# A change to a kernel

A Trainium2 kernel in raw Bass. Each change is traced through the code before it is run; then its result is given, and at the end why.

## The inputs

The reference program's inputs, by name, type and shape:

~~~text
x: float32 [8, 128, 512]
itok_B_2_6: int32 [8]
L0_cond_W_gate: float32 [1376, 512]
L0_cond_W_up: float32 [1376, 512]
L0_cond_W_down: float32 [512, 1376]
L0_cond_A_gate: float32 [1, 16, 16, 512]
L0_cond_B_gate: float32 [1, 16, 1376, 16]
L0_cond_A_up: float32 [1, 16, 16, 512]
L0_cond_B_up: float32 [1, 16, 1376, 16]
L0_cond_A_down: float32 [1, 16, 16, 1376]
L0_cond_B_down: float32 [1, 16, 512, 16]
L0_ffn_ln_w: float32 [512]
L0_ffn_gate_w: float32 [1792, 512]
L0_ffn_up_w: float32 [1792, 512]
L0_ffn_down_w: float32 [512, 1792]
~~~

## The kernel

This version passes the check below. Parts that the changes do not touch are left out, as marked.

~~~python
from contextlib import ExitStack
import concourse.bass as bass
from concourse import mybir
TOK, H, R, RANK, B = 1024, 512, 16, 16, 8
P = 128
KT = H // P
FC, FF = 11, 14
CH = 512
CR = 1376 - (FC - 1) * P
NC, NF = FC - 1, FF
G1, G2 = NC, NC + NF
S1, S2 = G1 - 2, G2 - 2
KS = 96
# ... lines 14 to 18 left out
KF = FF // 2
# ... lines 20 to 25 left out
PASSES = ((0, 0), (0, 1), (1, 0))
RING_C = (XT1, XT2, X22, XT3, XT4)
RING_F = (X11, XT1, XT2, X21, X22, XT3, XT4)
def build(nc, xT_in, idx_in, wsh_in, w0_in, wgu_in, wd_in, vs_in, vj_in, agu_in, bgu_in, ad_in, bd_in, lnw_in, out):
# ... lines 30 to 33 left out
    with ctx:
        def sb(name, shape, dt, where=ctx):
            return where.enter_context(nc.sbuf_tensor(name, shape, dt))
        def sem(name):
            return ctx.enter_context(nc.semaphore(name))
# ... lines 39 to 41 left out
        mask = sb("mask", [P, CH], f32)
        lnw = sb("lnw", [P, KT], f32)
        stat = sb("stat", [P, 2], f32)
        eps = sb("eps", [P, 1], f32)
        idx = sb("idx", [1, B], i32)
        xs = sb("xs", [P, 7, 2, 2, CH], f32r)
# ... lines 48 to 52 left out
        with ExitStack() as way:
            sb("skip_t", [P, 2, CH], f32, way)
            rt = sb("rt", [P, 2, CH], f32, way)
        with ExitStack() as way:
            xres = sb("xres", [P, 4, CH], f32, way)
        with ExitStack() as way:
            wsh_lo = sb("short_w_lo", [P, KT * 2 * 2 * P], f32r, way)
        mu = sb("mu", [P, 2, 2, CH], f32)
# ... lines 61 to 63 left out
        with ExitStack() as way:
# ... lines 65 to 67 left out
            tgu = sb("tgu", [P, 2, 2, CH], f32r, way)
            tneg = sb("tneg", [P, 2, CH], f32r, way)
# ... lines 70 to 79 left out
        with ExitStack() as way:
            sb("skip_0c", [P, TOK], f32, way)
            xa0 = sb("xa0", [P, KT, CH], f32, way)
            xa1 = sb("xa1", [P, KT, CH], f32, way)
            sb("skip_5", [P, TOK], f32, way)
            xsum_c = sb("xsum_c", [P, 4, 2, CH], f32, way)
# ... lines 86 to 88 left out
            agu_raw = sb("agu_raw", [P, B, 2, KT, RANK], f32, way)
        with ExitStack() as way:
            sb("skip_0", [P, 2, TOK], f32, way)
            xsum_f = sb("xsum_f", [P, 4, 2, CH], f32, way)
            sb("skip_6", [P, 3, TOK], f32, way)
            nx1 = sb("nx1", [P, KT, CH], f32, way)
            nx0 = sb("nx0", [P, KT, CH], f32, way)
            sqr = sb("sqr", [P, 2, CH], f32, way)
        with ExitStack() as way:
            sb("skip_11", [P, 11, TOK], f32, way)
            ad_raw = sb("ad_raw", [P, B, FC * RANK], f32, way)
        act = sb("act", [P, FF, TOK], f32)
        bank = [ctx.enter_context(nc.psum_tensor(f"bank{i}", [P, CH], f32)) for i in range(8)]
        A_BANK, B_BANK, G_BANK = [bank[0], bank[1]], [bank[2], bank[4]], [bank[5], bank[6]]
        L_BANK = bank[7]
        SHORT_BANK = [[bank[0], bank[5]], [bank[3], bank[1]]]
        UNIT_BANK = [(bank[3], bank[1]), (bank[6], bank[4]), (bank[2], bank[7]), (bank[6], bank[4])]
        Y_BANK = [[bank[0], bank[1], bank[2], bank[3]], [bank[4], bank[5], bank[6], bank[7]]]
# ... lines 107 to 112 stand in the diff
            "p (k g m) -> p k g m", g=2, k=KT)
        w0_flat = ws[:, 1, :, :, :].rearrange("p c s m -> p (c s m)")[:, 0:6 * 4 * P].rearrange("p (k s x) -> p k s x", k=3, s=2)
        w0_raw = wraw[:, :, :, :].rearrange("p a b n -> p (a b n)").rearrange("p (k x) -> p k x", k=KT)
        wsh = [part.rearrange("p (k g q m) -> p k g q m", k=KT, g=2, q=2)
               for part in (xs[:, XT3, :, :, :].rearrange("p s k n -> p (s k n)"), wsh_lo[:, :])]
        wsh_w = [part.rearrange("p k g q m -> p (k g) q m")[:, :, :, 0:CR] for part in wsh]
        raw_kg = wsh_raw.rearrange("p k g m -> p (k g) m").unsqueeze(2).to_broadcast([P, 2 * KT, 2, CR])
        def w0(s, k):
            return w0_flat[:, k, s, :] if k < 3 else w0_3[:, s, :]
        def w0_tile(s, k, g, i):
            return w0(s, k)[:, (2 * g + i) * P:(2 * g + i + 1) * P]
        def lora_a(s, b):
            at = CR + RANK * (b % 2)
            return wsh[s][:, :, :, b % 4 // 2, at:at + RANK].rearrange("p k g r -> p g k r")
        w10 = [[wdc[:, FC - 1, s, :] for s in range(2)]] + [[w10_more[:, i, s, :] for s in range(2)] for i in range(3)]
        vraw = wdr[:, :, :].rearrange("p a n -> p (a n)").rearrange("p (c m) -> p c m", m=256)
        jraw = wraw[:, :, :, :].rearrange("p a b n -> p (a b) n")
# ... lines 130 to 134 left out
        def act_at(f, t):
            return act[:, f, t * CH:(t + 1) * CH]
# ... lines 137 to 139 left out
        def slot_f(u, part):
            s = u % 14
            return xs[:, RING_F[s // 2], part, s % 2, :]
        DOWN = (("11", None, 0, DA_BANK), ("nt1", 3, None, DG_BANK), ("nt2", 1, None, DB_BANK), ("22", 2, None, DG_BANK),
                ("t3", 0, None, DB_BANK), ("21", None, 1, DA_BANK), ("t4", None, 2, DB_BANK))
        def down_op(i):
            name, k = DOWN[i // KF][0], i % KF
            return act_at(k + KF if name in ("21", "22") else k, 0 if name in ("11", "t3", "21") else 1)
        def down_w(i, part):
            form, j = DOWN[i // KF][1:3]
            return vs[:, i % KF, form, part, :] if j is None else ws[:, j % 2, i % KF, part, :]
        def xres_0(h):
            return act_at(KF + h, 1)
# ... lines 153 to 163 left out
        def a_bank(g):
            return (bank[7], bank[3])[g % 2] if g in (S1 + 2, S1 + 3) else A_BANK[g % 2]
# ... lines 166 to 170 left out
        s_idx, s_lnw, s_lnws, s_mask, s_warm = sem("idx_loaded"), sem("lnw_loaded"), sem("lnw_scaled"), sem("mask_made"), sem("warm_made")
# ... lines 172 to 174 left out
        s_x0_ld, s_x1_ld = [sem(f"x_half_0_loaded_{k}") for k in range(KT)], [sem(f"x_half_1_loaded_{k}") for k in range(2)]
        s_w0_ld, s_wsh_ld = [sem(f"first_w_loaded_{k}") for k in range(KT)], sem("short_w_loaded")
# ... lines 177 to 185 left out
        s_wsh_hi, s_wsh_lo, s_short = sem("short_w_hi"), sem("short_w_lo"), sem("short_projected")
# ... lines 187 to 208 left out
        s_ug, s_uu, s_us, s_um = sem("unit_gate"), sem("unit_up"), sem("unit_silu"), sem("unit_act")
        s_z, s_pre, s_res = sem("last_product"), sem("residual_with_copy"), sem("residual_added")
# ... lines 211 to 218 left out
        def _(sp):
# ... lines 220 to 243 left out
            for k in range(KT):
                sp.dma_start(xa0[:, k, :], xT_in[0, :, k, :]).then_inc(s_x0_ld[k], 16)
                sp.dma_start(w0_raw[:, k], w0_in[k]).then_inc(s_w0_ld[k], 16)
            sp.wait_ge(s_idx, 16)
            which = []
            for t in range(2):
                for b in range(4 * t, 4 * t + 4):
                    which.append(sp.value_load(idx[0:1, b:b + 1], min_val=0, max_val=R - 1))
                    sp.dma_start(agu_raw[:, b], agu_in[ds(which[b], 1)].rearrange(
                        "o p (g k r) -> (o p) g k r", g=2, k=KT)).then_inc(s_agu_ld[t], 16)
# ... lines 254 to 300 left out
            for j in range(3):
# ... lines 302 to 307 left out
                if j == 0:
                    sp.wait_ge(s_c22f, S2 // 2)
                    sp.wait_ge(s_c12f, S2 // 2)
                    for h in range(4):
                        sp.dma_start(xres[:, h, :], xT_in[1, :, h, :]).then_inc(s_xr_ld[h], 16)
# ... lines 313 to 315 left out
            for h in range(4):
                sp.dma_start(xres_0(h), xT_in[0, :, h, :]).then_inc(s_x0r_ld[h], 16)
            for h in range(4):
                sp.wait_ge(s_res, h + 1)
                sp.dma_start(out[1, :, h, :], xres[:, h, :]).then_inc(s_out[h], 16)
            for h in range(3):
                sp.wait_ge(s_res, h + 5)
                sp.dma_start(out[0, :, h, :], xres_0(h)).then_inc(s_out[h], 16)
            sp.wait_ge(s_res, 8)
            sp.dma_start(out[0, :, 3, 0:256], xres_0(3)[:, 0:256]).then_inc(s_out[3], 16)
# ... lines 326 to 329 left out
        def _(pool):
# ... lines 331 to 340 left out
            nc.gpsimd.memset(v32(tgu[KS:P, :, :, :]), 0.0).then_inc(s_pad, 1)
            nc.gpsimd.memset(v32(stk0[KS:P, :, :]), 0.0).then_inc(s_pad, 1)
            nc.gpsimd.memset(v32(stk1[KS:P, :, :]), 0.0).then_inc(s_pad, 1)
            nc.gpsimd.memset(v32(tneg[KS:P, :, :]), 0.0).then_inc(s_pad, 1)
# ... lines 345 to 347 left out
        def _(a):
# ... lines 349 to 365 left out
            def ca(j):
                a.wait_ge(s_q1, j + 1)
                if j >= 2:
                    a.wait_ge(s_c21[j % 2], j // 2)
                if j == 0:
                    a.wait_ge(s_us, 3)
                elif j == 1:
                    a.wait_ge(s_um, 4)
                elif j in (S1, S1 + 1):
                    a.wait_ge(s_ev, 3 if j == S1 else 5)
                elif j in (S1 + 2, S1 + 3):
                    a.wait_ge(s_save, j - S1 - 1)
                copy(B_BANK[j % 2][:, :], sqr[:, j % 2, :] if j in (S1 + 2, S1 + 3) else A_BANK[j % 2][:, :]).then_inc(s_ca, 1)
# ... lines 379 to 382 left out
            def cm(j):
                a.wait_ge(s_g, j + 1)
                if j == 0:
                    a.wait_ge(s_um, 3)
# ... lines 387 to 407 left out
                elif j >= 2:
                    a.wait_ge(s_c12f, j // 2)
                copy(mu[:, j % 2, 1, :], B_BANK[j % 2][:, :]).then_inc(s_cu, 1)
            def silu(out_ap, in_ap, scale=1.0):
                return nc.scalar.activation(out_ap, in_ap, ACT.Silu, scale=scale)
            def c11(j):
                a.wait_ge(s_q2, j + 1)
                silu(act_at(tiles_of(j)[0], 0), a_bank(j)[:, :]).then_inc(s_c11[0], 1)
            def c21(j):
                a.wait_ge(s_p4, j + 1)
                silu(act_at(tiles_of(j)[1], 0), B_BANK[0][:, :], -1.0).then_inc(s_c21[0], 1)
            def c12(j):
                a.wait_ge(s_c12, j + 1)
                part = act_at(tiles_of(j)[0], 1)
                silu(part, part).then_inc(s_s12, 1)
            def c22(j):
                part = act_at(tiles_of(j)[1], 1)
# ... lines 425 to 430 stand in the diff
                    a.wait_ge(s_raw_ld[c % 2], 16 * B * ((c + 1) // 2))
                    if c == 2:
# ... lines 433 to 440 stand in the diff
            def unit_silu(n):
                a.wait_ge(s_ug, n + 1)
                silu(unit_act(n), UNIT_BANK[n][0][:, :]).then_inc(s_us, 1)
            def t_hi(t):
                a.wait_ge(s_tm, 2 * t + 2)
                flat = tgu[:, t, :, :].rearrange("p g n -> p (g n)")
                raw = traw[32 * t:32 * t + 32, :, :].rearrange("p a n -> p (a n)")
                copy(flat[0:32, :], raw).then_inc(s_thi, 1)
                copy(flat[32:64, :], raw).then_inc(s_thi, 1)
            def t_neg():
                a.wait_ge(s_tlo, 1)
                copy(tneg[0:KS, :, :], v32(tgu[0:KS, 0, :, :]), -1.0).then_inc(s_tneg, 1)
            def short_silu(t):
                a.wait_ge(s_shl, t + 1)
                silu(act_at(10, t)[0:CR, :], SHORT_BANK[t][0][0:CR, :]).then_inc(s_shs, 1)
            def hi_wd(n):
                a.wait_ge(s_wd_ld[n % 2], 16 * (n // 2 + 1))
# ... lines 458 to 473 left out
            def act_c_ready(eng, u):
# ... lines 475 to 478 left out
                elif n < 2:
                    eng.wait_ge(s_um, 1 + 2 * t + n)
# ... lines 481 to 494 left out
            def hi_down(i):
                name, k = DOWN[i // KF][0], i % KF
# ... lines 497 to 504 left out
                copy(slot_f(i, 0), down_op(i)).then_inc(s_ahi, 1)
            def copy_q1():
                a.wait_ge(s_use, product_end(0))
                for i in range(2):
                    copy(DB_BANK[i][:, :], DA_BANK[i][:, :]).then_inc(s_dca, 1)
# ... lines 510 to 514 left out
            def copy_u2():
                a.wait_ge(s_use, product_end(2))
                a.wait_ge(s_vlo, KF)
                for i in range(2):
                    copy(du2[:, i, :], DB_BANK[i][:, :]).then_inc(s_dcu, 1)
# ... lines 520 to 530 left out
            def place_td(t):
                a.wait_ge(s_t, t + 1)
                for b in range(4):
                    first = t * CH + b * P
# ... lines 535 to 552 left out
                nc.scalar.activation(to, nx[t][:, h, :], ACT.Square).then_inc(s_sq, 1)
            def sum_hi(t):
                a.wait_ge(s_acc, 3 + 2 * t)
                copy(square_at(t, 0, 0), sqr[:, 0, :]).then_inc(s_sqhi, 1)
            def square_hi():
                a.wait_ge(s_ev, 8)
                nc.scalar.activation(square_at(1, 1, 0), nx1[:, 3, :], ACT.Square).then_inc(s_sqhi, 1)
            def rsqrt(t):
                a.wait_ge(s_nm, 1 + 2 * t)
                if t == 0:
                    a.wait_ge(s_warm, 3)
                    a.wait_ge(s_w10lo, 4)
                else:
                    a.wait_ge(s_nx, 4)
                nc.scalar.activation(rt[:, 1, :], N_BANK[t][:, :], ACT.Abs_reciprocal_sqrt, bias=eps[:, 0:1], scale=1.0 / H
                                     ).then_inc(s_rs, 1)
            def hi_x(ph, c, raw):
# ... lines 570 to 578 stand in the diff
                    copy(w0(0, k), w0_raw[:, k]).then_inc(s_w0hi, 1)
                a.wait_ge(s_x0_ld[k], 16)
# ... lines 581 to 587 stand in the diff
            for q in range(2):
                copy(wsh_w[0][:, :, q, :], raw_kg[:, :, q, :]).then_inc(s_wsh_hi, 1)
            a.wait_ge(s_agu_ld[0], 16 * 4)
            for b in range(4):
                hi_agu(b)
            a.wait_ge(s_x1_ld[0], 16)
            hi_x(0, X12, xa1[:, 0:2, :])
            a.wait_ge(s_x1_ld[1], 16)
            hi_x(0, X22, xa1[:, 2:4, :])
            stack_hi(0, 0)
            a.wait_ge(s_xsum[0], 1)
# ... lines 599 to 605 stand in the diff
            a.wait_ge(s_xsum[0], 2)
            hi_x(0, T_SLOT[1], xsum_c[:, 1])
            unit_silu(0)
            unit_silu(1)
            short_silu(0)
            a.wait_ge(s_raw0_ld[1], 16 * 4)
            stack_rows(0, 1, slice(0, 32))
# ... lines 613 to 619 stand in the diff
            stack_hi(1, 1)
            t_neg()
            unit_silu(2)
            unit_silu(3)
            short_silu(1)
            def last_block():
                a.wait_ge(s_xsum[0], 4)
# ... lines 627 to 633 stand in the diff
                    cm(j)
                    hi_down(1)
                    c21(j - 1)
                    c12(j - 1)
                elif j % 2 == 1:
                    c22(j - 1)
                    cm(j)
                    c12(j - 1)
                    c21(j - 1)
                else:
                    cm(j)
                if w_next(j) < last:
                    hi_a(w_of(w_next(j)))
                cu(j)
                if w_next(j) < last:
                    hi_b(w_of(w_next(j)))
                if S1 + 2 < j < S2 - 1 and j % 2 == 1:
                    hi_v((j - S1) // 2 - 1)
                if j % 2 == 0 and j != S1 + 2:
                    c11(j)
                if j == 0:
                    last_block()
                if j < S1 - 1:
# ... lines 657 to 663 stand in the diff
            for n in range(FC - 1):
                hi_wd(n)
                hi_ac(n)
                if n == 0:
                    cl(S1 - 1)
                elif n in (5, 7):
                    hi_a(G1 + (n - 5) // 2)
                elif n in (6, 8):
                    hi_b(G1 + (n - 6) // 2)
            for t in range(2):
                place_td(t)
            for v in range(4):
                hi_w10(v)
            hi_ac(10)
            for u in range(11, 18):
                hi_ac(u)
            nc.scalar.preload_act_table(ACT.Abs_reciprocal_sqrt)
# ... lines 681 to 705 left out
            ca(S1)
            rsqrt(1)
            ca(S1 + 1)
# ... lines 709 to 750 left out
            a.wait_ge(s_res, 9)
            nc.scalar.dma_start(out[0, :, 3, 256:CH], xres_0(3)[:, 256:CH]).then_inc(s_out[3], 16)
        @block.vector
        def _(v):
            def sub(out_ap, raw, part):
                return nc.vector.tensor_tensor(out_ap, raw, v32(part), ALU.subtract)
# ... lines 757 to 797 left out
            def c22_sum(j):
# ... lines 799 to 801 left out
                if j < S1:
                    v.wait_ge(s_cl, j + 1)
                    nc.vector.tensor_tensor(to, m5, B_BANK[j % 2][:, :], ALU.subtract).then_inc(s_b22, 1)
# ... lines 805 to 817 left out
                nc.vector.tensor_tensor(part, part, a_bank(j)[:, :], ALU.mult).then_inc(s_c11[1], 1)
            def c21(j):
                v.wait_ge(s_p4, j + 1)
                v.wait_ge(s_c21[0], j // 2 + 1)
                part = act_at(tiles_of(j)[1], 0)
                nc.vector.scalar_tensor_tensor(part, B_BANK[1][:, :], -1.0, part, ALU.mult, ALU.mult
                                               ).then_inc(s_c21[1], 1)
            def lo_x(ph, value, out_ap, raw, part):
                v.wait_ge(s_xhi[ph], value)
                sub(out_ap, raw, part).then_inc(s_xlo[ph], 1)
            def stack_lo(c, t):
                v.wait_ge(s_stkhi, 4 * c + 2 * t + 2)
                part = (slice(2 * t, 2 * t + 2), slice(0, CHUNK[c]))
                sub(stk[c % 2][32:64, part[0], part[1]], raw[c % 2][0:32, part[0], part[1]],
                    stk[c % 2][0:32, part[0], part[1]]).then_inc(s_stklo, 1)
            def unit_mul(n):
                v.wait_ge(s_us, n + 1)
# ... lines 835 to 843 stand in the diff
            def t_lo(t):
                v.wait_ge(s_thi, 2 * t + 2)
                v.wait_ge(s_tm, 2 * t + 2)
                flat = tgu[:, t, :, :].rearrange("p g n -> p (g n)")
                sub(flat[64:KS, :], traw[32 * t:32 * t + 32, :, :].rearrange("p a n -> p (a n)"), flat[32 * t:32 * t + 32, :]).then_inc(s_tlo, 1)
            def short_act(t):
                v.wait_ge(s_shs, t + 1)
                part = act_at(10, t)[0:CR, :]
                nc.vector.tensor_tensor(part, part, SHORT_BANK[t][1][0:CR, :], ALU.mult).then_inc(s_shm, 1)
            def lo_wd(n):
                v.wait_ge(s_wdhi, n + 1)
                sub(wdc[:, n, 1, :], wdr[:, n % 2, :], wdc[:, n, 0, :]).then_inc(s_wdlo, 1)
            def sums_v(k):
                v.wait_ge(s_v_ld, 16 * (k + 1))
                for q, (to, more) in enumerate(((3, 0), (0, 1), (1, 3), (2, 1))):
                    if q >= 1:
                        v.wait_ge(s_vsum, 4 * k + q)
# ... lines 861 to 870 left out
            def down_sum(name, k):
                b11, t, b21, b22 = act_at(k, 0), act_at(k, 1), act_at(k + KF, 0), act_at(k + KF, 1)
                if name == "nt1":
                    v.wait_ge(s_c11[1], S1 // 2 + k + 1)
                    v.wait_ge(s_c12f, S1 // 2 + k + 1)
                    ins = nc.vector.tensor_tensor(t, b11, t, ALU.subtract)
                elif name == "nt2":
# ... lines 878 to 880 left out
                    ins = nc.vector.scalar_tensor_tensor(t, t, -1.0, b22, ALU.mult, ALU.subtract)
                elif name == "t3":
# ... lines 883 to 885 left out
                    ins = nc.vector.scalar_tensor_tensor(b11, t, -1.0, b11, ALU.mult, ALU.subtract)
                else:
# ... lines 888 to 890 left out
                    ins = nc.vector.scalar_tensor_tensor(t, t, -1.0, b21, ALU.mult, ALU.subtract)
                ins.then_inc(s_dsum, 1)
            def lo_down(i):
                name, k = DOWN[i // KF][0], i % KF
# ... lines 895 to 897 left out
                sub(slot_f(i, 1), down_op(i), slot_f(i, 0)).then_inc(s_alo, 1)
# ... lines 899 to 951 left out
            def x_sum(ph, i):
                x0, x1, s = (xa0, xa1, xsum_c) if ph == 0 else (nx0, nx1, xsum_f)
                if i == 0:
                    nc.vector.tensor_tensor(s[:, 0], x0[:, 0:2, :], x1[:, 0:2, :], ALU.subtract).then_inc(s_xsum[ph], 1)
                else:
                    v.wait_ge(s_xsum[ph], min(i, 2))
                    half = (x1[:, 2:4, :], x0[:, 0:2, :], x0[:, 2:4, :])[i - 1]
                    nc.vector.scalar_tensor_tensor(s[:, i], s[:, min(i - 1, 1)], -1.0, half, ALU.mult, ALU.subtract
# ... lines 960 to 968 left out
            for g in range(2):
                cols = slice(256 * g, 256 * g + 256)
                v.wait_ge(s_w0_ld[0], 16)
                nc.vector.tensor_copy(w0(0, 0)[:, cols], w0_raw[:, 0, cols]).then_inc(s_w0hi0, 1)
            for g in range(2):
                cols = slice(256 * g, 256 * g + 256)
                v.wait_ge(s_w0hi0, g + 1)
                sub(w0(1, 0)[:, cols], w0_raw[:, 0, cols], w0(0, 0)[:, cols]).then_inc(s_w0lo, 1)
            for k in range(KT):
# ... lines 978 to 990 left out
            nc.vector.tensor_copy(mask[96:P, 256:CH], mask[32:64, 256:CH]).then_inc(s_maskr, 1)
# ... lines 992 to 1113 left out
            lo_t(1, 0)
            c11(S1 + 1)
            x_sum(1, 2)
            lo_t(1, 1)
            lo_t(1, 2)
            x_sum(1, 3)
            c12(S1)
            c12_begin(S1 + 1)
            lo_t(1, 3)
            c22_sum(S1)
            c22_sum(S1 + 1)
            c12_end(S1 + 1)
            c11(S1 + 3)
            for j in range(S1 + 2, S2):
                group(j, S1, S2)
            c22_sum(S2 - 1)
            def with_copy(h, ready, kept, op):
# ... lines 1131 to 1137 stand in the diff
                    v.wait_ge(s_z, h - 1)
                if second:
# ... lines 1140 to 1147 stand in the diff
                    for h in range(4):
                        with_copy(h, *((s_dcu, du2, ALU.add) if h < 2 else (s_dcm, dm5, ALU.subtract)))
                elif i % KF == 0 and p == 5:
                    for h in range(2):
                        residual(h, 3, DG_BANK, ALU.add, False)
                elif i % KF == 0 and p == 6:
                    for h in range(2, 4):
                        residual(h, 4, DB_BANK, ALU.subtract, False)
                if p in (2, 4, 6) and k == 0:
                    down_sum(("nt2", "t3", "t4")[p // 2 - 1], 0)
                if p in J_AT:
                    lo_j(KF * J_AT.index(p) + k)
                if p in (2, 4, 6) and k + 1 < KF:
                    down_sum(("nt2", "t3", "t4")[p // 2 - 1], k + 1)
                lo_down(i)
                if i == 3:
                    c22_act(S2 - 1)
                elif i == 4:
                    c21(S2 - 1)
                elif i == 5:
                    lo_v(KF - 2)
                elif i == KF - 1:
                    down_sum("nt1", KF - 1)
                elif i == 2 * KF - 1:
                    sums_v(KF - 1)
                    lo_v(KF - 1)
# ... lines 1174 to 1181 stand in the diff
            def product(z, j, w, c, start, ks=range(2)):
                for k in ks:
                    for s, r in PASSES:
                        ins = mm(z[:, :], w_slot(j)[:, w, s, k * P:(k + 1) * P], xs[:, c, r, k, :],
                                 start=(start and k == 0 and s == 0 and r == 0), stop=(k == 1 and s == 1),
                                 skip_group_check=True)
                return ins
            def lora(z, c, cols, g, t, neg=False, alone=False):
                t_op = tneg[:, g, :] if neg else tgu[:, t, g, :]
                m = cols.stop - cols.start
                for q in range(2):
                    half = slice(256 * q, 256 * q + 256)
                    ins = mm(z[0:m, half], stk[c % 2][:, 2 * t + q, cols], t_op[:, half],
                             start=(alone and q == 0), stop=(q == 1), skip_group_check=True)
                return ins
            def group_lora(z, j, i, t, neg=False, alone=False):
                first = 256 * (j % 2) + P * i
                return lora(z, 1 + j // 2, slice(first, first + P), j % 2, t, neg, alone)
            def q1(j):
# ... lines 1201 to 1215 left out
                if j == S1 + 1:
                    sum_squares(1, 0)
                    product(a_bank(j), j, W11, X11, True, range(1))
                    sum_squares(1, 1)
                    product(a_bank(j), j, W11, X11, True, range(1, 2)).then_inc(s_q1, 1)
                else:
                    product(a_bank(j), j, W11, X11, True).then_inc(s_q1, 1)
            def g_prod(j):
                pe.wait_ge(s_wblo, w_of(j) - 1)
                if j in (0, S1):
                    pe.wait_ge(s_xlo[j // S1], (XC, XF)[j // S1]["t1"])
                if j == 0:
                    pe.wait_ge(s_shm, 1)
                elif j == 1:
                    pe.wait_ge(s_us, 4)
                elif j in (S1, S1 + 1):
                    pe.wait_ge(s_c11[j - S1], S1 // 2 + 1)
                if j >= 2:
                    pe.wait_ge(s_c12, j - 1)
                product(g_bank(j), j, WS1, XT1, True).then_inc(s_g, 1)
            def p4(j):
                pe.wait_ge(s_b22, j + 1)
                if j in (0, S1):
                    pe.wait_ge(s_xlo[j // S1], (XC, XF)[j // S1]["t4"])
                ins = product(B_BANK[j % 2], j, W22, XT4, False)
                if j < S1:
                    ins = group_lora(B_BANK[j % 2], j, 1, 0, neg=True)
                ins.then_inc(s_p4, 1)
            def p6(j):
                pe.wait_ge(s_ca, j + 1)
                if j in (0, S1):
                    pe.wait_ge(s_xlo[j // S1], (XC, XF)[j // S1]["t2"])
                product(B_BANK[j % 2], j, WS2, XT2, False).then_inc(s_p6, 1)
            def q2(j):
# ... lines 1250 to 1253 left out
                ins = product(a_bank(j), j, W12, X21, False)
                if j >= S1:
                    ins.then_inc(s_q2, 1)
            def p3(j):
# ... lines 1258 to 1260 left out
                else:
                    pe.wait_ge(s_cm, j + 1)
                ins = product(G_BANK[j % 2], j, WS4, X22, j in (S1, S1 + 1))
                if j >= S1:
                    ins.then_inc(s_p3, 1)
            def group_loras(j):
                pe.wait_ge(s_stklo, 2 * (1 + j // 2) + 2)
                group_lora(A_BANK[j % 2], j, 0, 0).then_inc(s_q2, 1)
                group_lora(G_BANK[j % 2], j, 0, 1).then_inc(s_p3, 1)
                if j == 0:
                    pe.wait_ge(s_tneg, 1)
                group_lora(L_BANK, j, 1, 1).then_inc(s_l22, 1)
            def p7(j):
                pe.wait_ge(s_cu, j + 1)
                if j in (0, S1):
                    pe.wait_ge(s_xlo[j // S1], (XC, XF)[j // S1]["t3"])
                product(B_BANK[j % 2], j, WS3, XT3, False).then_inc(s_p7, 1)
# ... lines 1278 to 1290 stand in the diff
                if j not in (S1 + 2, S1 + 3):
                    q2(j)
                p3(j)
                if j < S1:
                    group_loras(j)
                p7(j)
            def x_op(k, t, part):
                return xs[:, ((X11, X12), (X21, X22))[k // 2][t], part, k % 2, :]
            def unit_lora(n, g):
                i, t = UNITS[n]
                first = 256 + 256 * g + P * i
                return lora(UNIT_BANK[n][g], 0, slice(first, first + P), g, t)
            pe.wait_ge(s_warm, 1)
            for i in range(WARM):
                mm(B_BANK[i % 2][:, :].rearrange("p (k n) -> p k n", k=KT), ones[:, :],
                   ones[:, :].unsqueeze(1).to_broadcast([P, KT, P]), start=True, stop=True)
            for i in range(WARM_HALF):
                mm(B_BANK[i % 2][:, 0:256].rearrange("p (k n) -> p k n", k=2), ones[:, :],
                   ones[:, :].unsqueeze(1).to_broadcast([P, 2, P]), start=True, stop=True)
            def first_units():
                for k in range(KT):
                    if k >= 1:
                        pe.wait_ge(s_w0hi, k)
                    pe.wait_ge(s_xhi[0], k + 1)
                    for s, r in ((0, 0), (1, 0), (0, 1)):
                        if r == 1:
                            pe.wait_ge(s_xlo[0], k + 1)
                        for g in range(2):
                            if k == 0 and r == 0:
                                pe.wait_ge((s_w0hi0, s_w0lo)[s], g + 1)
                            elif s == 1 and g == 0:
                                pe.wait_ge(s_w0lo, k + 2)
                            for i in range(2):
                                mm(UNIT_BANK[i][g][:, :], w0_tile(s, k, g, i), x_op(k, 0, r),
                                   start=(k == 0 and s == 0 and r == 0), stop=(k == KT - 1 and r == 1), skip_group_check=True)
            def conv_0(n, g):
                for k in range(KT):
                    if k % 2 == 0:
                        pe.wait_ge(s_xlo[0], XC["12"] + k // 2)
                    for s, r in PASSES:
# ... lines 1331 to 1347 stand in the diff
                for n in range(2 * t, 2 * t + 2):
                    unit_lora(n, 0).then_inc(s_ug, 1)
                    unit_lora(n, 1).then_inc(s_uu, 1)
                for g in range(2):
                    ins = lora(SHORT_BANK[t][g], 0, slice(g * P, g * P + P), g, t)
                ins.then_inc(s_shl, 1)
            first_units()
            pe.wait_ge(s_wsh_lo, 2)
            pe.wait_ge(s_agu_lo, 4)
            short(0)
            conv_0(2, 0)
            conv_0(2, 1)
            pe.wait_ge(s_pad, 4)
            first_loras(0)
            pe.wait_ge(s_agu_lo, B)
            short(1)
            pe.wait_ge(s_us, 2)
            pe.wait_ge(s_um, 2)
# ... lines 1366 to 1370 left out
            def down(z, wd, x, h, start):
                for s, r in PASSES:
                    ins = mm(z[:, :], wd[:, s, h * P:(h + 1) * P], x[r],
                             start=(start and s == 0 and r == 0), stop=False, skip_group_check=True)
                return ins
            def main_c(t, n, heads=range(4)):
                u = 11 * t + n
                for h in heads:
                    ins = down(Y_BANK[t][h], wdc[:, n, :, :], (slot_c(u, 0), slot_c(u, 1)), h, n == 0)
                return ins
            def t_c(t):
                for n in range(FC):
                    for b in range(4):
                        tokens, col = slice(b * P, (b + 1) * P), RANK * (b % 2)
                        ins = mm(T_BANK[t][32 * b:32 * b + 32, tokens], ad[:, 2 * t + b // 2, n, col:col + 2 * RANK],
                                 act_at(ORDER_C[n], t)[:, tokens], start=(n == 0), stop=(n == FC - 1), skip_group_check=True)
                return ins
            def last_c(t, h):
                for q in range(2):
                    half = slice(256 * q, 256 * q + 256)
                    for s, r in PASSES:
                        ins = mm(Y_BANK[t][h][:, half], w10[2 * t + q][s][:, h * P:(h + 1) * P], slot_c(11 * t + 10, r)[:, half],
                                 start=False, stop=(s == 1), skip_group_check=True)
                return ins
            def sum_squares(t, i):
                pe.wait_ge(s_sqlo, t + i + 1)
                for r in range(2):
                    ins = mm(N_BANK[t][:, :], ones[:, :], square_at(t, i, r),
                             start=(i == 0 and r == 0), stop=(i == t and r == 1), skip_group_check=True)
                ins.then_inc(s_nm, 1)
# ... lines 1401 to 1403 left out
            for n in range(10):
# ... lines 1405 to 1407 left out
                if n == 0:
                    p4(S1 - 1)
                if n == 3:
# ... lines 1411 to 1415 left out
                    pe.wait_ge(s_um, 4)
# ... lines 1417 to 1427 left out
            for n in range(7):
                pe.wait_ge(s_alo, 11 + n + 1)
                ins = main_c(1, n)
                if n == 0:
                    ins.then_inc(s_use, 1)
                elif n in (3, 6):
                    ins.then_inc(s_wx, 1)
# ... lines 1435 to 1449 left out
            close(3)
            q1(S1)
            q1(S1 + 1)
            q2(S1)
            q2(S1 + 1)
            q1(S1 + 2)
            q1(S1 + 3)
            q2(S1 + 2)
            q2(S1 + 3)
            for j in range(S1, S1 + 2):
                p3(j)
            for j in range(S1, S1 + 2):
                g_prod(j)
            for j in range(S1, S1 + 2):
                p6(j)
            for j in range(S1, S1 + 2):
                p7(j)
            for j in range(S1 + 2, S2):
                group(j)
            def down_item(i, tiles=range(2)):
                p, k = i // KF, i % KF
                for h in tiles:
                    for s, r in PASSES:
                        ins = mm(DOWN[p][3][h][:, :], down_w(i, s)[:, h * P:(h + 1) * P], slot_f(i, r),
# ... lines 1474 to 1479 stand in the diff
                    if p == 0:
                        pe.wait_ge(s_c11[0], S1 // 2 + 2)
                        pe.wait_ge(s_c11[1], S1 // 2 + 2)
                    elif p == 1:
                        pe.wait_ge(s_c12, S2 - 1)
                        pe.wait_ge(s_c11[1], S2 // 2)
                    elif p == 2:
                        pe.wait_ge(s_dca, 2)
                    elif p == 3:
                        pe.wait_ge(s_dcm, 2)
                    elif p == 4:
                        pe.wait_ge(s_dcu, 2)
                    elif p == 5:
                        pe.wait_ge(s_dca, 2)
                    elif p == 6:
                        pe.wait_ge(s_res, 4)
                pe.wait_ge(s_alo, 22 + i + 1)
                if p in (0, 5, 6):
                    pe.wait_ge(s_jlo, KF * (0, 5, 6).index(p) + k + 1)
                elif p == 1:
                    pe.wait_ge(s_vlo, V_ORDER.index(k) + 1)
                if i < 7 * KF - 3:
                    ins = down_item(i)
# ... lines 1503 to 1511 stand in the diff
    import concourse.bacc as bacc
    from concourse.bass_utils import run_bass_kernel_spmd
    def arr(name):
        return np.asarray(inputs[name])
    def pad_rows(w, rows):
        return np.concatenate([w, np.zeros((rows - w.shape[0],) + w.shape[1:], w.dtype)], 0)
    def pairs(w, apart):
        t = w.reshape(2 * apart, P, 2, 256 // P, P).transpose(0, 2, 4, 3, 1).reshape(2 * apart, 2, P, 256)
        return np.stack([np.stack([t[i + apart, 0], t[i, 0], t[i, 1], t[i + apart, 1]], 1).reshape(P, 4 * 256)
                         for i in range(apart)])
    def groups(gate, up, apart):
        return np.stack([pairs(gate, apart), pairs(up, apart)], 1).reshape(2 * apart, P, 4 * 256)
    seq_b = [(0, 10), (1, 10)] + [(g, p + 5 * i) for p in range(5) for g in range(2) for i in range(2)]
    x = arr("x").reshape(TOK, H)
    wg, wu = arr("L0_cond_W_gate"), arr("L0_cond_W_up")
    short = np.stack([wg[NC * P:], wu[NC * P:]])
# ... lines 1528 to 1535 left out
    feeds = {
        "xT_in": x.T.reshape(KT, P, 2, CH).transpose(2, 1, 0, 3),
        "idx_in": arr("itok_B_2_6").reshape(1, B),
        "wsh_in": short.reshape(2, CR, KT, P).transpose(3, 2, 0, 1),
        "w0_in": np.stack([[w[f * P:f * P + P] for f in (0, NC // 2)] for w in (wg, wu)]).reshape(
            2, 2, P, KT, P).transpose(3, 4, 0, 1, 2).reshape(KT, P, 4 * P),
# ... lines 1542 to 1546 left out
        "agu_in": a_gu.reshape(2, R, RANK, KT, P).transpose(1, 4, 0, 3, 2).reshape(R, P, 2 * KT * RANK),
# ... lines 1548 to 1550 left out
        "lnw_in": arr("L0_ffn_ln_w").reshape(KT, P).T,
# ... lines 1552 to 1556 left out
    out = nc.dram_tensor("out", (2, P, KT, CH), mybir.dt.float32, kind="ExternalOutput").ap()
# ... lines 1558 to 1560 left out
~~~

## The check

Each version is built for the chip and then run in the instruction-level simulator with its race detector on. The run must end, and the outputs must be finite and agree with the reference within bounds. A version can fail by a data race, a semaphore race, a deadlock, NaN or inf, wrong values, a read of memory that it has not written, or a refusal by the build. The simulator fills memory that was never written with NaN and refuses most reads of bytes that still belong to an earlier tile.

## Change 1, to the kernel above

~~~diff
--- before.py
+++ after.py
@@ -107,6 +107,7 @@
         T_BANK = [bank[7], bank[6]]
         N_BANK = [bank[0], bank[3]]
         DA_BANK, DB_BANK, DG_BANK = [bank[3], bank[7]], [bank[0], bank[2]], [bank[5], bank[1]]
+        E_BANK = [bank[4], bank[6]]
         xa, nx = [xa0, xa1], [nx0, nx1]
         raw, stk = [raw0, raw1], [stk0, stk1]
         wsh_raw = xsum_c[:, 0, :, :].rearrange("p a b -> p (a b)")[:, 0:2 * KT * CR].rearrange(
@@ -425,6 +426,10 @@
                 a.wait_ge(s_b22, j + 1)
                 silu(part, part, 1.0 if j < S1 else -1.0).then_inc(s_s22, 1)
             def stack_hi(c, t):
+                stack_ready(c, t)
+                stack_rows(c, t, slice(0, 32))
+                stack_rows(c, t, slice(64, KS))
+            def stack_ready(c, t):
                 if c == 0:
                     a.wait_ge(s_raw0_ld[t], 16 * 4)
                 elif t == 0:
@@ -433,8 +438,6 @@
                         a.wait_ge(s_uu, 4)
                     elif c >= 3:
                         a.wait_ge(s_p4, 2 * c - 4)
-                stack_rows(c, t, slice(0, 32))
-                stack_rows(c, t, slice(64, KS))
             def stack_rows(c, t, rows):
                 part = (slice(2 * t, 2 * t + 2), slice(0, CHUNK[c]))
                 copy(stk[c % 2][rows, part[0], part[1]], raw[c % 2][0:32, part[0], part[1]]).then_inc(s_stkhi, 1)
@@ -570,9 +573,9 @@
                 copy(xs[:, c, 0, :, :], raw).then_inc(s_xhi[ph], 1)
             def hi_agu(b):
                 copy(lora_a(0, b), agu_raw[:, b]).then_inc(s_agu_hi, 1)
-            nc.scalar.dma_start(idx[:, :], idx_in[:, :]).then_inc(s_idx, 16)
             a.wait_ge(s_warm, 2)
             silu(stat[:, 1:2], stat[:, 0:1]).then_inc(s_table, 1)
+            nc.scalar.dma_start(idx[:, :], idx_in[:, :]).then_inc(s_idx, 16)
             for k in range(KT):
                 if k >= 1:
                     a.wait_ge(s_w0_ld[k], 16)
@@ -581,7 +584,7 @@
                 copy(xs[:, (X11, X21)[k // 2], 0, k % 2, :], xa0[:, k, :]).then_inc(s_xhi[0], 1)
                 if k == 0:
                     nc.scalar.dma_start(wsh_raw, wsh_in).then_inc(s_wsh_ld, 16)
-                if k == 2:
+                if k == 3:
                     for i in range(2):
                         nc.scalar.dma_start(xa1[:, 2 * i:2 * i + 2, :], xT_in[1, :, 2 * i:2 * i + 2, :]).then_inc(s_x1_ld[i], 16)
             a.wait_ge(s_wsh_ld, 16)
@@ -599,7 +602,7 @@
             hi_x(0, T_SLOT[0], xsum_c[:, 0])
             hi_a(2)
             t_hi(0)
-            a.wait_ge(s_short, 1)
+            a.wait_ge(s_short, 2)
             a.wait_ge(s_agu_ld[1], 16 * 4)
             for b in range(4, B):
                 hi_agu(b)
@@ -613,7 +616,7 @@
             stack_rows(0, 1, slice(64, KS))
             stack_hi(1, 0)
             hi_b(2)
-            a.wait_ge(s_short, 2)
+            a.wait_ge(s_short, 4)
             a.wait_ge(s_xsum[0], 3)
             hi_x(0, T_SLOT[2], xsum_c[:, 2])
             t_hi(1)
@@ -627,7 +630,8 @@
                 a.wait_ge(s_uu, 4)
                 hi_x(0, XT4, xsum_c[:, 3])
             def group(j, last):
-                ca(j)
+                if j != 1:
+                    ca(j)
                 if j == S2 - 1:
                     c22(j - 1)
                     hi_down(0)
@@ -657,7 +661,12 @@
                     cl(j)
             for j in range(S1):
                 group(j, S1)
-                if j < 6:
+                if j == 0:
+                    stack_ready(2, 0)
+                    stack_rows(2, 0, slice(0, 32))
+                    ca(1)
+                    stack_rows(2, 0, slice(64, KS))
+                elif j < 6:
                     stack_hi(j // 2 + 2, j % 2)
                 elif j == 6:
                     place_ad()
@@ -835,9 +844,9 @@
                 v.wait_ge(s_uu, n + 1)
                 nc.vector.tensor_tensor(unit_act(n), unit_act(n), UNIT_BANK[n][1][:, :], ALU.mult).then_inc(s_um, 1)
             def t_mask(t):
-                v.wait_ge(s_short, t + 1)
                 more = mask[96:P, 256:CH].unsqueeze(1).to_broadcast([32, 2, 256])
                 for g in range(2):
+                    v.wait_ge(s_short, 2 * t + g + 1)
                     nc.vector.tensor_tensor(traw[32 * t:32 * t + 32, 2 * g:2 * g + 2, :],
                                             SHORT_BANK[t][g][96:P, :].rearrange("p (q n) -> p q n", q=2), more, ALU.mult
                                             ).then_inc(s_tm, 1)
@@ -1131,7 +1140,7 @@
                 v.wait_ge(s_xr_ld[h], 16)
                 v.wait_ge(ready, h % 2 + 1)
                 nc.vector.tensor_tensor(xres[:, h, :], xres[:, h, :], kept[:, h % 2, :], op).then_inc(s_pre, 1)
-            def residual(h, product, bank_of, op, second, cols=slice(0, CH)):
+            def residual(h, product, bank_of, op, second):
                 if product < 6:
                     v.wait_ge(s_use, product_end(product))
                 else:
@@ -1140,8 +1149,9 @@
                     v.wait_ge(s_x0r_ld[h], 16)
                 else:
                     v.wait_ge(s_pre, h + 1)
-                part = (xres_0(h) if second else xres[:, h, :])[:, cols]
-                nc.vector.tensor_tensor(part, part, bank_of[h % 2][:, cols], op).then_inc(s_res, 1)
+                part = xres_0(h) if second else xres[:, h, :]
+                ins = nc.vector.tensor_tensor(part, part, bank_of[h % 2][:, :], op)
+                ins.then_inc(s_pre if second and h == 3 else s_res, 1)
             for i in range(2, 7 * KF):
                 p, k = i // KF, i % KF
                 if i % KF == 0 and p == 4:
@@ -1174,8 +1184,12 @@
             for h in range(2):
                 residual(h, 5, DA_BANK, ALU.add, True)
             residual(2, 6, DB_BANK, ALU.subtract, True)
+            residual(3, 6, DB_BANK, ALU.subtract, True)
             for q in range(2):
-                residual(3, 6, DB_BANK, ALU.subtract, True, slice(q * 256, q * 256 + 256))
+                v.wait_ge(s_pre, 5)
+                v.wait_ge(s_z, 3 + q)
+                part = xres_0(3)[:, 256 * q:256 * q + 256]
+                nc.vector.tensor_tensor(part, part, E_BANK[q][:, 256 * q:256 * q + 256], ALU.subtract).then_inc(s_res, 1)
         @block.tensor
         def _(pe):
             mm = nc.tensor.matmul
@@ -1278,13 +1292,17 @@
             def group(j):
                 if j not in (S1 + 2, S1 + 3):
                     q1(j)
-                g_prod(j)
-                if j == 1:
-                    p6(1)
-                    p4(0)
-                else:
-                    if j == S1 + 2:
-                        p4(S1)
+                if j != S1 + 3:
+                    g_prod(j)
+                if j in (1, S1 + 3):
+                    p6(j)
+                    p4(j - 1)
+                elif j == S1 + 2:
+                    p4(S1)
+                    p4(S1 + 1)
+                    g_prod(S1 + 3)
+                    p6(j)
+                else:
                     if j > 0:
                         p4(j - 1)
                     p6(j)
@@ -1331,17 +1349,17 @@
                         mm(UNIT_BANK[n][g][:, :], w0_tile(s, k, g, UNITS[n][0]), x_op(k, 1, r),
                            start=(k == 0 and s == 0 and r == 0), stop=(k == KT - 1 and s == 1), skip_group_check=True)
             def short(t):
-                for k in range(KT):
-                    for g in range(2):
-                        if t == 1 and k == 0:
-                            pe.wait_ge((s_us, s_um)[g], 1)
+                for g in range(2):
+                    if t == 1:
+                        pe.wait_ge((s_us, s_um)[g], 1)
+                    for k in range(KT):
                         for s, r in PASSES:
                             for q in range(2):
                                 half = slice(256 * q, 256 * q + 256)
                                 ins = mm(SHORT_BANK[t][g][:, half], wsh[s][:, k, g, q, :], x_op(k, t, r)[:, half],
                                          start=(k == 0 and s == 0 and r == 0 and q == 0), stop=(k == KT - 1 and s == 1 and q == 1),
                                          skip_group_check=True)
-                ins.then_inc(s_short, 1)
+                    ins.then_inc(s_short, 1)
             def first_loras(t):
                 pe.wait_ge(s_tlo, t + 1)
                 pe.wait_ge(s_stklo, t + 1)
@@ -1474,6 +1492,13 @@
                                  start=(p < 2 and k == 0 and s == 0 and r == 0), stop=(k == KF - 1 and s == 1),
                                  skip_group_check=True)
                 return ins
+            def end_item(i, q):
+                half = slice(256 * q, 256 * q + 256)
+                for s, r in PASSES:
+                    ins = mm(E_BANK[q][:, half], down_w(i, s)[:, P:2 * P], slot_f(i, r)[:, half],
+                             start=(i == 7 * KF - 2 and s == 0 and r == 0), stop=(i == 7 * KF - 1 and s == 1),
+                             skip_group_check=True)
+                return ins
             for i in range(7 * KF):
                 p, k = i // KF, i % KF
                 if i % KF == 0:
@@ -1503,9 +1528,13 @@
                     ins.then_inc(s_use, 1)
                 if i == 1:
                     p4(S2 - 1)
-            for h in range(2):
-                for i in range(7 * KF - 3, 7 * KF):
-                    ins = down_item(i, range(h, h + 1))
+            for i in range(7 * KF - 3, 7 * KF):
+                ins = down_item(i, range(1))
+            ins.then_inc(s_z, 1)
+            down_item(7 * KF - 3, range(1, 2)).then_inc(s_z, 1)
+            for q in range(2):
+                for i in range(7 * KF - 2, 7 * KF):
+                    ins = end_item(i, q)
                 ins.then_inc(s_z, 1)
 def kernel(**inputs):
     import numpy as np
~~~

### Trace

1. Hunks in diff order:
 - Adds `E_BANK` = banks 4 and 6.
 - Splits `stack_hi` into `stack_ready` and two `stack_rows`.
 - Moves the `idx` DMA behind a ScalarE silu.
 - Moves the `xa1` DMAs from k == 2 to k == 3.
 - Doubles the ScalarE thresholds on `s_short` (1 to 2, 2 to 4).
 - Moves `ca(1)` between the two row copies of `stack(2,0)`.
 - `t_mask` waits for `2 * t + g + 1`.
 - `residual` loses `cols`, and its last full-width call increments `s_pre`; two half-width subtracts from `E_BANK` follow.
 - PE `group` reorders `g_prod`, `p4`, `p6` at j = 1, 10, 11.
 - `short(t)` runs g outermost and increments per g.
 - Adds `end_item`; the last PE items now give four `s_z` increments.

2. Constants: KF = 7, NC = 10, NF = 14, S1 = 8, S2 = 22, CR = 1376 - 1280 = 96, 7*KF = 49.

3. `idx` DMA: SP reaches `sp.wait_ge(s_idx, 16)` after its x and w0 loads. ScalarE first waits `s_warm >= 2`; the `s_x0_ld` and `s_w0_ld` waits come later. No printed producer of `s_warm` depends on `idx`. The `xa1` loads are only issued one step later, and `s_x1_ld` is waited after the loop. Both moves merely shift issue time.

4. `short(0)`: g=0 fills bank0 with k=0..3, start only at k=0, s=0, r=0, q=0. The Trainium skill's PSUM page says `first_mm` clears the bits of the whole bank in the written quadrants, so the q=1 half then overwrites where its bit is clear, and later k accumulate. g=1 does the same in bank5. The counts are 1 then 2. `short(1)` uses bank3 after `s_us >= 1` and bank1 after `s_um >= 1`, the readers of `UNIT_BANK[0]`; the counts are 3 and 4.

5. Does `t_mask` read a bank under write? t=0, g=0 reads bank0 at `s_short >= 1` while PE writes bank5; t=1, g=0 reads bank3 at 3 while PE writes bank1. The banks differ. `first_loras(t)` later accumulates into the same banks, but waits `s_tlo >= t+1`, and `t_lo` waits `s_tm >= 2t+2`. The mask reads are finished by then.

6. Overwrites of short weights: `hi_agu(4..7)` reuses the columns of b=0..3 and waits `s_short >= 2`, all of `short(0)`. `hi_x(0, T_SLOT[2], ...)` may cover XT3, where the high short weights sit, and follows `s_short >= 4`. `t_hi(0)` waits `s_tm` 2. Other `s_short` waits, if any, would be in left-out lines and cannot be judged.

7. `ca(1)` moved: order is group(0), `stack_ready(2,0)`, rows 0:32 (count 9 in `s_stkhi`), `ca(1)`, rows 64:96 (count 10). `stack_ready` keeps the `raw_ld` and `s_uu >= 4` waits. `ca(1)` needs `s_q1 >= 2` and `s_um >= 4`; bank4's last unit reader is covered by the latter. `group(1)` skips `ca`, so `s_ca` still gets j in order.

8. Can `ca(1)` deadlock? It needs PE `q1(1)`, after `p7(0)`. `p7(0)` needs `cu(0)`, issued earlier on ScalarE; `group_loras(0)` needs `s_stklo >= 4`, from stacks 0 and 1. `cl(0)` also precedes `ca(1)`. The ScalarE pre-loop holds only `hi_a(2)`, so w 3 must be cast in group(0), also ahead of `ca(1)`. VectorE's `stack_lo(2, 0)` now waits, through count 10, on `q1(1)`. If it sat before the w 3 low part on VectorE, a cycle would close. That vector `group` is left out, so this remains open without evidence of a cycle.

9. PE j = 10 and 11. Now: `g_prod(10)`, `p4(8)`, `p4(9)`, `g_prod(11)`, `p6(10)`, `p3(10)`, `p7(10)`; then `p6(11)`, `p4(10)`, `p3(11)`, `p7(11)`. Each runs once, and `s_g`, `s_p4`, `s_p6` each stay in j order. A middle trip j=12 takes the else branch: `p4(11)`, `p6(12)`, as before; j=0 gives `p6(0)` alone.

10. Does early `g_prod(11)` overwrite or stall? It waits `s_c12 >= 10`; `c12_end(S1 + 1)` comes on VectorE before `group(10)`, needing no `p6(10)` visible in print. Its bank is from a left-out `g_bank`; the `s_c12` guard is independent of position. It also waits `s_wblo >= w_of(11) - 1`. `q1(11)` already ran, so w 11's a part is cast before `group(10)`; the b part should be earlier too, though the vector placement is not printed.

11. `p6(11)` before `p4(10)`: `p6(11)` needs `s_ca >= 12`. `ca(11)` needs `s_c21[1] >= 5`, the pair 8/9, hence `p4(9)`, already issued. It also needs `s_save` 2. ScalarE issues `ca(11)` before `c22(10)` and `c21(10)`, so nothing printed makes it need `p4(10)`. The banks are 4 and 2, distinct.

12. Tail on PE: items 46, 47, 48 go to bank0 for tile 0, `s_z` = 1. Item 46 goes to bank2 for tile 1, `s_z` = 2. Then q=0: items 47, 48 into bank4 columns 0:256, `s_z` = 3; q=1 into bank6 columns 256:512, `s_z` = 4. All `s_alo` and `s_jlo` waits up to i=48 were passed in the preceding loop. `down_w(i, s)[:, P:2 * P]` is the h=1 weight block.

13. Are banks 4 and 6 free? `DOWN` uses 3, 7, 0, 2, 5, 1 only. The last printed reader of bank4 is VectorE `c21(S2 - 1)` at i=4; PE has waited `s_alo` = 22+49, given after it on the FIFO VectorE queue. Bank6's last group work precedes the down loop on both readers, and `s_alo` follows `s_ahi` for ScalarE. Starts: item 47, s=0, r=0 for each q, in separate banks. That closes ordering.

14. Arithmetic: bank2 holds the total through item 46, E holds 47 and 48. Result = x - bank2 - E, equal to the former subtraction. Bank2 has no final `stop`; the skill says `last_mm` has no observable effect, a synchronised partial read is allowed, and the call carries `skip_group_check=True`.

15. VectorE tail: `residual(2)` waits `s_z` 1; `residual(3)` waits 2, sends `s_pre` to 5. The halves wait `s_pre >= 5`, covering the read-after-write, and `s_z` 3 and 4. `s_res` runs 4, 5, 6, 7, then 8 and 9. SP writes columns 0:256 at 8, ScalarE 256:512 at 9. Earlier `s_pre` waits reach 4 at most and stay unambiguous. Each op has one PSUM input and an fp32 SBUF output.

16. Weighing: no printed line gives a fault. The riskiest new access is `end_item` into banks 4 and 6, closed by `pe.wait_ge(s_alo, 22 + i + 1)`. The residual risk is a cycle through the left-out vector order around `stack_lo(2, 0)` or w 11's low part; a deadlock would be the likeliest failure. The forecast is a pass.

Verdict before the run: it passes the check (chance of passing: 80 in 100).

### Result

The version passed the check.

## Why change 1 passed

A near version failed with a data race:

~~~text
PsumBankConflict: PSUM bank conflict (core 0): DVE READ(bank2) and the earlier PE WRITE(bank2) both use PSUM bank 2, partitions 0-31, and nothing orders them: the earlier instruction is PE instruction #1901 and engine DVE is only synchronized with PE instructions through #1892.
Prior Instruction I-5109 :  PE Matmult out=[dt.float32@bank2_set+256:[[512, 128], [1, 256]]] in=[dt.float32r@xs_set+2304:[[14336, 128], [1, 256]], dt.float32r@ws_set+3456:[[7168, 128], [1, 128]]] start_tensor_calc=False stop_tensor_calc=True tile_size=(128, 128) tile_position=(0, 0)  update:S[last_product]++1
[cut]
~~~

From that version to this one:

~~~diff
--- before.py
+++ after.py
@@ -108,4 +108,5 @@
         N_BANK = [bank[0], bank[3]]
         DA_BANK, DB_BANK, DG_BANK = [bank[3], bank[7]], [bank[0], bank[2]], [bank[5], bank[1]]
+        E_BANK = [bank[4], bank[6]]
         xa, nx = [xa0, xa1], [nx0, nx1]
         raw, stk = [raw0, raw1], [stk0, stk1]
@@ -1140,15 +1141,16 @@
                 v.wait_ge(ready, h % 2 + 1)
                 nc.vector.tensor_tensor(xres[:, h, :], xres[:, h, :], kept[:, h % 2, :], op).then_inc(s_pre, 1)
-            def residual(h, product, bank_of, op, second, cols=slice(0, CH)):
+            def residual(h, product, bank_of, op, second):
                 if product < 6:
                     v.wait_ge(s_use, product_end(product))
                 else:
-                    v.wait_ge(s_z, h - 1 + cols.start // 256)
+                    v.wait_ge(s_z, h - 1)
                 if second:
                     v.wait_ge(s_x0r_ld[h], 16)
                 else:
                     v.wait_ge(s_pre, h + 1)
-                part = (xres_0(h) if second else xres[:, h, :])[:, cols]
-                nc.vector.tensor_tensor(part, part, bank_of[h % 2][:, cols], op).then_inc(s_res, 1)
+                part = xres_0(h) if second else xres[:, h, :]
+                ins = nc.vector.tensor_tensor(part, part, bank_of[h % 2][:, :], op)
+                ins.then_inc(s_pre if second and h == 3 else s_res, 1)
             for i in range(2, 7 * KF):
                 p, k = i // KF, i % KF
@@ -1183,6 +1185,10 @@
                 residual(h, 5, DA_BANK, ALU.add, True)
             residual(2, 6, DB_BANK, ALU.subtract, True)
+            residual(3, 6, DB_BANK, ALU.subtract, True)
             for q in range(2):
-                residual(3, 6, DB_BANK, ALU.subtract, True, slice(q * 256, q * 256 + 256))
+                v.wait_ge(s_pre, 5)
+                v.wait_ge(s_z, 3 + q)
+                part = xres_0(3)[:, 256 * q:256 * q + 256]
+                nc.vector.tensor_tensor(part, part, E_BANK[q][:, 256 * q:256 * q + 256], ALU.subtract).then_inc(s_res, 1)
         @block.tensor
         def _(pe):
@@ -1479,11 +1485,18 @@
             for j in range(S1 + 2, S2):
                 group(j)
-            def down_item(i, tiles=range(2), cols=slice(0, CH)):
+            def down_item(i, tiles=range(2)):
                 p, k = i // KF, i % KF
                 for h in tiles:
                     for s, r in PASSES:
-                        ins = mm(DOWN[p][3][h][:, cols], down_w(i, s)[:, h * P:(h + 1) * P], slot_f(i, r)[:, cols],
+                        ins = mm(DOWN[p][3][h][:, :], down_w(i, s)[:, h * P:(h + 1) * P], slot_f(i, r),
                                  start=(p < 2 and k == 0 and s == 0 and r == 0), stop=(k == KF - 1 and s == 1),
                                  skip_group_check=True)
+                return ins
+            def end_item(i, q):
+                half = slice(256 * q, 256 * q + 256)
+                for s, r in PASSES:
+                    ins = mm(E_BANK[q][:, half], down_w(i, s)[:, P:2 * P], slot_f(i, r)[:, half],
+                             start=(i == 7 * KF - 2 and s == 0 and r == 0), stop=(i == 7 * KF - 1 and s == 1),
+                             skip_group_check=True)
                 return ins
             for i in range(7 * KF):
@@ -1519,7 +1532,8 @@
                 ins = down_item(i, range(1))
             ins.then_inc(s_z, 1)
+            down_item(7 * KF - 3, range(1, 2)).then_inc(s_z, 1)
             for q in range(2):
-                for i in range(7 * KF - 3, 7 * KF):
-                    ins = down_item(i, range(1, 2), slice(256 * q, 256 * q + 256))
+                for i in range(7 * KF - 2, 7 * KF):
+                    ins = end_item(i, q)
                 ins.then_inc(s_z, 1)
 def kernel(**inputs):
~~~

The risky place is the tail, where VectorE starts subtracting tile 1 while TensorE is still multiplying. It holds because no bank that VectorE reads receives a later product. `down_item(7 * KF - 3, range(1, 2)).then_inc(s_z, 1)` is the last write to bank 2, and `residual(3, ...)` waits for `s_z` 2. The two halves of items 47 and 48 then go to separate banks, `E_BANK = [bank[4], bank[6]]`. `v.wait_ge(s_z, 3 + q)` releases bank 4 at 3, while TensorE may still write bank 6, and bank 6 at 4.

The near version kept both column halves in bank 2. Its first half-width read waited for `s_z` 2, and nine matmuls of the other half (three items, three passes) followed. The message matches: VectorE is synchronized through #1892, and the conflicting write is #1901, nine later, at `bank2_set+256` with `update:S[last_product]++1`. The read is thus likely the q = 0 subtract, on disjoint columns.

The rule comes from the message and the Trainium skill's PSUM page: ordering is needed per bank and quadrant, and disjoint columns still collide. `v.wait_ge(s_pre, 5)` separately orders the read-after-write on `xres_0(3)`; its absence was not run.

On a chip. No chip run of this version is shown, and a pass in the simulator leaves that open.

The trace in hindsight. The forecast was right. Steps 12, 13 and 15 decided it: they recount `s_z` as 1 to 4, place the halves in banks 4 and 6, and match them to waits 2, 3 and 4. Step 1 is false in one item: at j = 1 the order on TensorE does not change, since both versions issue `g_prod(1)`, `p6(1)`, `p4(0)`; only j = 10 and 11 are reordered. Step 8 says that the ScalarE pre-loop holds only `hi_a(2)`, but the diff prints `hi_b(2)` there too; w 3 is in neither call, so its conclusion does not change. The argument is thin in one place: it never says outright that bank 2 has no write after `s_z` 2, or that reading bank 4 beside a write of bank 6 is what makes the split safe. Step 8 infers from the left-out `w_next` that w 3 is cast in group(0). Step 10 relies on an unseen `g_bank` and vector placement, and step 13 on unseen readers of bank 6. The pass settles the deadlock doubts of steps 8, 10 and 16 for the simulator.

To carry over. When a PSUM result is released to VectorE in column halves while TensorE continues, check that no later matmul writes the bank and quadrant being read without waiting for the read; disjoint columns do not help, separate banks do. Count the matmuls behind each semaphore value.
